# A change to a kernel

A Trainium2 kernel in Tile for eight cores. Each change is traced through the code before it is run; then its result is given, and at the end why.

## The inputs

From the reference program:

~~~python
kernel_name = 'mk_prb_d1_jaxref_r8_49c55d'
_drawn_inputs = setup_float32
def setup_float32(seed: int=0):
    np.random.seed(seed)
    _w = jnp.asarray
    def _L0_attn_setup():
        import jax, jax.numpy as jnp
        import numpy as np
        D_MODEL = 256
        HEADS = 16
        HEAD_DIM = D_MODEL // HEADS
        key = jax.random.key(0)
        k1, k2, k3 = jax.random.split(key, 3)
        B, S = (1, 256)
        x = jax.random.normal(k1, (B, S, D_MODEL), dtype=jnp.float32)
        Wqkv_w = jax.random.normal(k2, (D_MODEL + 2 * HEAD_DIM, D_MODEL), dtype=jnp.float32) * D_MODEL ** (-0.5)
        Wqkv_b = jnp.zeros((D_MODEL + 2 * HEAD_DIM,), dtype=jnp.float32)
        out_w = jax.random.normal(k3, (D_MODEL, D_MODEL), dtype=jnp.float32) * D_MODEL ** (-0.5)
        out_b = jnp.zeros((D_MODEL,), dtype=jnp.float32)
        return {'x': x, 'Wqkv_w': Wqkv_w, 'Wqkv_b': Wqkv_b, 'out_w': out_w, 'out_b': out_b}
    _L0_attn_in = _L0_attn_setup()
    def _L0_ffn_setup():
        import jax, jax.numpy as jnp
        import numpy as np
        D_MODEL = 256
        FFN_HIDDEN = 256
        N_EXPERTS = 16
        TOP_K = 4
        key = jax.random.key(0)
        k1, k2, k3, k4, k5 = jax.random.split(key, 5)
        scale = 1.0 / np.sqrt(D_MODEL)
        x = jax.random.normal(k1, (2, 512, D_MODEL), dtype=jnp.float32)
        w_router = jax.random.normal(k2, (N_EXPERTS, D_MODEL), dtype=jnp.float32) * scale
        w_gate = jax.random.normal(k3, (N_EXPERTS, D_MODEL, FFN_HIDDEN), dtype=jnp.float32) * scale
        w_up = jax.random.normal(k4, (N_EXPERTS, D_MODEL, FFN_HIDDEN), dtype=jnp.float32) * scale
        w_down = jax.random.normal(k5, (N_EXPERTS, FFN_HIDDEN, D_MODEL), dtype=jnp.float32) * (1.0 / np.sqrt(FFN_HIDDEN))
        return {'x': x, 'w_router': w_router, 'w_gate': w_gate, 'w_up': w_up, 'w_down': w_down}
    _L0_ffn_in = _L0_ffn_setup()
    _d = {'L0_attn_x': _L0_attn_in['x'], 'L0_attn_Wqkv_w': _L0_attn_in['Wqkv_w'], 'L0_attn_Wqkv_b': _L0_attn_in['Wqkv_b'], 'L0_attn_out_w': _L0_attn_in['out_w'], 'L0_attn_out_b': _L0_attn_in['out_b'], 'L0_ffn_w_router': _L0_ffn_in['w_router'], 'L0_ffn_w_gate': _L0_ffn_in['w_gate'], 'L0_ffn_w_up': _L0_ffn_in['w_up'], 'L0_ffn_w_down': _L0_ffn_in['w_down']}
    _x0 = _d['L0_attn_x']
    _d['L0_attn_x'] = jax.random.normal(jax.random.fold_in(jax.random.key(0), 1), (8, 256, 256), dtype=_x0.dtype)
    del _x0
    return _d
def setup_float32(seed=0):
    import zlib
    import numpy as np
    out = dict(_drawn_inputs(seed))
    spreads = {'L0_attn_Wqkv_b': (0.0, 0.1), 'L0_attn_out_b': (0.0, 0.1)}
    factors = {}
    for name, (base, spread) in spreads.items():
        noise = np.random.default_rng([zlib.crc32(name.encode()), seed]).standard_normal(out[name].shape)
        drawn = base * np.exp(spread * noise) if base else spread * noise
        out[name] = jnp.asarray(drawn.astype(out[name].dtype))
    for name, factor in factors.items():
        out[name] = (out[name] * factor).astype(out[name].dtype)
    return out
def setup_inputs():
    return {k: jnp.asarray(v).astype(jnp.bfloat16) for k, v in setup_float32(0).items()}
~~~

## The kernel

This version passes the check below.

~~~python
from concourse import mybir
import concourse.bass as bass
from concourse.masks import make_identity
from concourse.replica_groups import get_cc_xor_peer_info
ACT = mybir.ActivationFunctionType
OP = mybir.AluOpType
ET = mybir.EngineType
BF = mybir.dt.bfloat16
F32 = mybir.dt.float32
U32 = mybir.dt.uint32
ALL8 = ("core_a", "core_b", "hbm")
NE = 16
N_TANH = 6
N_SPLIT = 3
def input_shard_spec():
    return {"L0_attn_x": (ALL8, None, None)}
def route_to_rank0(arm, rank):
    first = arm.logical - arm.logical % 8
    return get_cc_xor_peer_info(first + rank, rank, node_id_4=arm.node_id_4)
def arrivals_at_rank0(arm):
    return sum(route_to_rank0(arm, r).peer_dma_mask.bit_count() for r in range(1, 8))
def kernel(tc, ins, outs):
    nc = tc.nc
    out = outs[0]
    x = ins["L0_attn_x"]
    wqkv, bqkv = ins["L0_attn_Wqkv_w"], ins["L0_attn_Wqkv_b"]
    wo, bo = ins["L0_attn_out_w"], ins["L0_attn_out_b"]
    wr = ins["L0_ffn_w_router"]
    wg, wu, wd = ins["L0_ffn_w_gate"], ins["L0_ffn_w_up"], ins["L0_ffn_w_down"]
    with (
        tc.tile_pool(name="const", bufs=1) as cp,
        tc.tile_pool(name="work", bufs=3) as wp,
        tc.tile_pool(name="safe", bufs=1) as sp,
        tc.tile_pool(name="ps", bufs=6, space=bass.MemoryType.PSUM) as ps,
        tc.tile_pool(name="psacc", bufs=1, space=bass.MemoryType.PSUM) as pacc,
    ):
        def bank(shape, dt=F32):
            return ps.tile(shape, dt, name="bank", tag="bank")
        x_sb = cp.tile([128, 2, 256], BF, name="x_sb")
        nc.sync.dma_start(out=x_sb[:], in_=x[0].rearrange("(n p) d -> p n d", p=128))
        wq_sb = cp.tile([128, 2, 256], BF, name="wq_sb")
        nc.scalar.dma_start(out=wq_sb[:], in_=wqkv[0:256, :].rearrange("(n p) d -> p n d", p=128))
        wkv_sb = cp.tile([32, 256], BF, name="wkv_sb")
        nc.sync.dma_start(out=wkv_sb[:], in_=wqkv[256:288, :])
        bq_pad = cp.tile([1, 20, 32], BF, name="bq_pad")
        nc.vector.memset(bq_pad[:], 0.0)
        nc.sync.dma_start(out=bq_pad[:, 16:20, 0:16], in_=bqkv[256:272].rearrange("(o r) -> o r", o=1).unsqueeze(1).broadcast_to([1, 4, 16]))
        wr_sb = cp.tile([16, 256], BF, name="wr_sb")
        nc.scalar.dma_start(out=wr_sb[:], in_=wr[:, :])
        nc.scalar.dma_start(out=bq_pad[:, 0:16, 0:16], in_=bqkv[0:256].rearrange("(o h r) -> o h r", o=1, h=16))
        W = {}
        wo_sb = cp.tile([128, 2, 256], BF, name="wo_sb")
        groups = [(0, 1), (1, 2), (2, 4), (4, 6), (6, 8), (8, 10), (10, 12), (12, 14), (14, 16)]
        for a, b in groups:
            for nm, src in (("g", wg), ("u", wu), ("d", wd)):
                t = cp.tile([128, b - a, 2, 256], BF, name=f"w{nm}{a}")
                nc.sync.dma_start(out=t[:], in_=src[a:b].rearrange("e (k p) h -> p e k h", p=128))
                for e in range(a, b):
                    W[nm, e] = t[:, e - a]
            if a == 2:
                nc.sync.dma_start(out=wo_sb[:], in_=wo[:, :].rearrange("(n p) d -> p n d", p=128))
        warm = cp.tile([128, 256], BF, name="warm")
        nc.vector.memset(warm[:], 0.0)
        ident = cp.tile([128, 128], BF, name="ident")
        bv_row = cp.tile([1, 16], BF, name="bv_row")
        bo_row = cp.tile([1, 256], BF, name="bo_row")
        with tc.manual_schedule(engines={ET.Pool, ET.Activation}):
            make_identity(nc, ident[:])
            nc.gpsimd.dma_start(out=bv_row[:], in_=bqkv[272:288].rearrange("(o e) -> o e", o=1))
            nc.gpsimd.dma_start(out=bo_row[:], in_=bo[:].rearrange("(o e) -> o e", o=1))
            nc.scalar.preload_act_table_set("sqrt_and_others")
        ones = cp.tile([128, 128], BF, name="ones")
        nc.vector.memset(ones[:], 1.0)
        wqT = cp.tile([128, 2, 16, 32], BF, name="wqT")
        nc.vector.memset(wqT[:], 0.0)
        wkT = cp.tile([128, 2, 4, 32], BF, name="wkT")
        nc.vector.memset(wkT[:], 0.0)
        lg = cp.tile([128, 2, 20], F32, name="lg")
        nc.vector.memset(lg[:], 3.0e38)
        c = cp.tile([128, 2, 4, 32], BF, name="c")
        nc.gpsimd.memset(c[:], 0.0)
        V = cp.tile([128, 2, 17], BF, name="V")
        nc.gpsimd.memset(V[:, :, 16:17], 1.0)
        st = cp.tile([128, 2, 6], F32, name="st")
        mv = cp.tile([128, 2, 2], F32, name="mv")
        rstd = cp.tile([128, 2], F32, name="rstd")
        eps = cp.tile([128, 1], F32, name="eps")
        nc.gpsimd.memset(eps[:], 1e-5)
        xn = cp.tile([128, 2, 256], BF, name="xn")
        xT = cp.tile([128, 2, 256], BF, name="xT")
        xnT = cp.tile([128, 2, 256], BF, name="xnT")
        wrT = cp.tile([128, 2, 16], BF, name="wrT")
        wvT = cp.tile([128, 2, 16], BF, name="wvT")
        bcol = cp.tile([128, 5], F32, name="bcol")
        w1 = cp.tile([128, 16], F32, name="w1")
        m8 = cp.tile([128, 2, 8], F32, name="m8")
        rep = cp.tile([128, 2, 20], F32, name="rep")
        nb = cp.tile([128, 2], F32, name="nb")
        ex = cp.tile([128, 2, 16], F32, name="ex")
        mk = cp.tile([128, 2, 16], F32, name="mk")
        em = cp.tile([128, 2, 16], F32, name="em")
        sm = cp.tile([128, 2], F32, name="sm")
        rs = cp.tile([128, 2], F32, name="rs")
        cT = cp.tile([128, 256], BF, name="cT")
        qT = cp.tile([128, 4, 256], BF, name="qT")
        kT = cp.tile([128, 256], BF, name="kT")
        P0 = cp.tile([128, 16, 256], BF, name="P0")
        P1 = cp.tile([128, 16, 128], BF, name="P1")
        P0v = P0[:].rearrange("p (j i) q -> p i j q", i=4)
        P1v = P1[:].rearrange("p (j i) q -> p i j q", i=4)
        ctx = cp.tile([128, 2, 256], BF, name="ctx")
        Z = cp.tile([128, 2, 16], F32, name="Z")
        flag = cp.tile([1, 1], F32, name="flag")
        woT = cp.tile([128, 2, 256], BF, name="woT")
        ctxT = cp.tile([128, 2, 256], BF, name="ctxT")
        acc = [pacc.tile([128, 256], F32, name=f"acc{n}") for n in range(2)]
        G, H, CB, XC = {}, {}, {}, {}
        def transposes(src, ks=(0, 1)):
            t = bank([128, 2, 256], BF)
            for k in ks:
                for n in range(2):
                    nc.tensor.transpose(t[:, k, n * 128 : (n + 1) * 128], src[:, n, k * 128 : (k + 1) * 128], ident[:])
            return t
        def keep_warm(count, n=256):
            for _ in range(count):
                nc.tensor.matmul(acc[0][:, 0:n], lhsT=warm[:, 0:128], rhs=warm[:, 0:n], start=True, stop=True)
        def layer_norm():
            for n in range(2):
                nc.vector.bn_stats(out=st[:, n], in_=x_sb[:, n])
                nc.vector.bn_aggr(out=mv[:, n], in_=st[:, n])
            std = cp.tile([128, 2], F32, name="std")
            nc.scalar.activation(std[:], mv[:, :, 1], ACT.Sqrt, bias=eps[:])
            nc.vector.tensor_copy(xT[:], xT_ps[:])
            nc.vector.reciprocal(rstd[:], std[:])
        def normalise():
            for n in range(2):
                nc.vector.tensor_scalar(
                    out=xn[:, n], in0=x_sb[:, n], scalar1=mv[:, n, 0:1], scalar2=rstd[:, n : n + 1],
                    op0=OP.subtract, op1=OP.mult,
                )
        def transpose_xn():
            for n in range(2):
                b = bank([128, 2, 128], BF)
                for k in range(2):
                    nc.tensor.transpose(b[:, k], xn[:, n, k * 128 : (k + 1) * 128], ident[:])
                nc.vector.tensor_copy(xnT[:, :, n * 128 : n * 128 + 128], b[:])
        def seed_acc():
            for n in range(2):
                nc.tensor.matmul(acc[n][:], lhsT=ident[:], rhs=x_sb[:, n], start=True, stop=False)
                nc.tensor.matmul(acc[n][:], lhsT=ones[0:1, :], rhs=bo_row[:], start=False, stop=False)
        def q_weights(m):
            tp = bank([128, 2, 128], BF)
            for k in range(2):
                nc.tensor.transpose(tp[:, k], wq_sb[:, m, k * 128 : (k + 1) * 128], ident[:])
            nc.scalar.activation(wqT[:, :, 8 * m : 8 * m + 8, 0:16], tp[:].rearrange("p k (h r) -> p k h r", r=16), ACT.Copy)
        def kv_weights():
            tp = bank([128, 2, 32], BF)
            for k in range(2):
                nc.tensor.transpose(tp[:, k], wkv_sb[:, k * 128 : (k + 1) * 128], ident[0:32, 0:32])
            nc.scalar.copy(wkT[:, :, :, 0:16], tp[:, :, 0:16].unsqueeze(2).broadcast_to([128, 2, 4, 16]))
            nc.scalar.copy(wvT[:], tp[:, :, 16:32])
        def bias_columns():
            bps = bank([128, 5])
            for j in range(5):
                nc.tensor.matmul(bps[:, j : j + 1], lhsT=bq_pad[:, 4 * j : 4 * j + 4].rearrange("p i r -> p (i r)"), rhs=ones[0:1, 0:1], start=True, stop=True)
            nc.vector.tensor_copy(bcol[:], bps[:])
        def router_weights():
            tp = bank([128, 2, 16], BF)
            for k in range(2):
                nc.tensor.transpose(tp[:, k], wr_sb[:, k * 128 : (k + 1) * 128], ident[0:16, 0:16])
            nc.vector.tensor_copy(wrT[:], tp[:])
        L = {}
        def logits():
            l_ps = bank([128, 3, 16])
            for n in range(2):
                for k in range(2):
                    nc.tensor.matmul(l_ps[:, n], lhsT=xT[:, k, n * 128 : (n + 1) * 128], rhs=wrT[:, k], start=k == 0, stop=k == 1)
            for k in range(2):
                nc.tensor.matmul(l_ps[:, 2], lhsT=ones[:], rhs=wrT[:, k], start=k == 0, stop=k == 1)
            return l_ps
        def router_logits(l_ps):
            nc.vector.tensor_scalar(out=w1[:], in0=l_ps[:, 2], scalar1=-1.0, scalar2=None, op0=OP.mult)
            for n in range(2):
                nc.vector.scalar_tensor_tensor(out=lg[:, n, 0:16], in0=w1[:], scalar=mv[:, n, 0:1], in1=l_ps[:, n], op0=OP.mult, op1=OP.add)
        def top4():
            for n in range(2):
                nc.vector.max(out=m8[:, n], in_=lg[:, n])
            nc.vector.scalar_tensor_tensor(out=nb[:], in0=m8[:, :, 4], scalar=-1.0, in1=rstd[:], op0=OP.mult, op1=OP.mult)
            for n in range(2):
                nc.scalar.activation(ex[:, n], lg[:, n, 0:16], ACT.Exp, bias=nb[:, n : n + 1], scale=rstd[:, n : n + 1])
                nc.vector.match_replace(out=rep[:, n], in_to_replace=m8[:, n], in_values=lg[:, n], imm_value=-3.0e38)
            nc.vector.tensor_tensor(out=mk[:], in0=rep[:, :, 0:16], in1=lg[:, :, 0:16], op=OP.not_equal)
        def weights_of_experts():
            for n in range(2):
                nc.vector.scalar_tensor_tensor(out=em[:, n], in0=ex[:, n], scalar=1.0, in1=mk[:, n], op0=OP.mult, op1=OP.mult, accum_out=sm[:, n : n + 1])
            nc.vector.reciprocal(rs[:], sm[:])
            for n in range(2):
                nc.vector.tensor_scalar(
                    out=c[:, n, :, 0:16], in0=em[:, n].unsqueeze(1).broadcast_to([128, 4, 16]), scalar1=rs[:, n : n + 1], scalar2=None, op0=OP.mult
                )
        def transpose_c():
            ct_ps = bank([128, 2, 128], BF)
            for n in range(2):
                nc.tensor.transpose(ct_ps[:, n], c[:, n].rearrange("p g e -> p (g e)"), ident[:])
            return ct_ps
        def coeff_rows(ct_ps):
            nc.vector.tensor_copy(cT[:], ct_ps[:].rearrange("e n t -> e (n t)"))
        def coeff(e):
            cb = wp.tile([128, 256], BF, name="cb", bufs=4)
            nc.vector.stream_shuffle(out=cb[:].bitcast(U32), in_=cT[:].bitcast(U32), mask=[e] * 32)
            CB[e] = cb
        def scaled_x(e):
            if e not in CB:
                coeff(e)
            xc = wp.tile([128, 2, 256], BF, name="xc", bufs=4)
            nc.gpsimd.tensor_tensor(out=xc[:], in0=xnT[:], in1=CB[e][:].unsqueeze(1).broadcast_to([128, 2, 256]), op=OP.mult)
            XC[e] = xc
        def gate_up(e):
            g, u = bank([128, 2, 256]), bank([128, 2, 256])
            for dst, nm, src in ((g, "g", xnT), (u, "u", XC.get(e, xnT))):
                for m in range(2):
                    for k in range(2):
                        nc.tensor.matmul(dst[:, m], lhsT=W[nm, e][:, k, m * 128 : m * 128 + 128], rhs=src[:, k], start=k == 0, stop=k == 1)
            G[e] = (g, u)
        def glu(e, post=None):
            g, u = G[e]
            s = wp.tile([128, 2, 256], BF, name="s")
            h = wp.tile([128, 2, 256], BF, name="h", bufs=5)
            if e < N_TANH:
                a = wp.tile([128, 2, 256], BF, name="a")
                nc.scalar.activation(s[:], g[:], ACT.Tanh, scale=0.5)
                nc.vector.scalar_tensor_tensor(out=a[:], in0=s[:], scalar=1.0, in1=g[:], op0=OP.add, op1=OP.mult)
                if post:
                    post()
                nc.vector.scalar_tensor_tensor(out=h[:], in0=u[:], scalar=0.5, in1=a[:], op0=OP.mult, op1=OP.mult)
            else:
                nc.scalar.activation(s[:], g[:], ACT.Silu)
                nc.vector.tensor_tensor(out=h[:], in0=s[:], in1=u[:], op=OP.mult)
            H[e] = h
        def scale_h(e):
            hc = wp.tile([128, 2, 256], BF, name="hc")
            nc.vector.tensor_tensor(out=hc[:], in0=H[e][:], in1=CB[e][:].unsqueeze(1).broadcast_to([128, 2, 256]), op=OP.mult)
            H[e] = hc
        def down(e):
            for n in range(2):
                for k in range(2):
                    nc.tensor.matmul(acc[n][:], lhsT=H[e][:, k, n * 128 : n * 128 + 128], rhs=W["d", e][:, k], start=False, stop=False)
        def gate_up_half(e, n):
            t = slice(n * 128, n * 128 + 128)
            gu = bank([128, 2, 2, 128])
            for q, (nm, src) in enumerate((("g", xnT), ("u", XC[e]))):
                for m in range(2):
                    for k in range(2):
                        nc.tensor.matmul(gu[:, q, m], lhsT=W[nm, e][:, k, m * 128 : m * 128 + 128], rhs=src[:, k, t], start=k == 0, stop=k == 1)
            s = wp.tile([128, 2, 128], BF, name="s2")
            h = wp.tile([128, 2, 128], BF, name="h2")
            nc.scalar.activation(s[:], gu[:, 0], ACT.Silu)
            nc.vector.tensor_tensor(out=h[:], in0=s[:], in1=gu[:, 1], op=OP.mult)
            H[e, n] = h
        def down_half(e, n):
            for k in range(2):
                nc.tensor.matmul(acc[n][:], lhsT=H[e, n][:, k], rhs=W["d", e][:, k], start=False, stop=e == NE - 1 and k == 1)
        def kv():
            b = bank([128, 512])
            k_ps, v_ps = b[:, 0:256], b[:, 256:288].rearrange("p (n r) -> p n r", n=2)
            for k in range(2):
                nc.tensor.matmul(k_ps, lhsT=wkT[:, k].rearrange("p i r -> p (i r)"), rhs=xnT[:, k], start=k == 0, stop=k == 1)
            for n in range(2):
                for k in range(2):
                    nc.tensor.matmul(v_ps[:, n], lhsT=xnT[:, k, n * 128 : (n + 1) * 128], rhs=wvT[:, k], start=k == 0, stop=False)
                nc.tensor.matmul(v_ps[:, n], lhsT=ones[0:1, :], rhs=bv_row[:], start=False, stop=True)
            nc.vector.tensor_scalar(out=kT[:], in0=k_ps, scalar1=bcol[:, 4:5], scalar2=None, op0=OP.add)
            nc.scalar.copy(V[:, :, 0:16], v_ps)
        def q_proj(j):
            q_ps = bank([128, 256]) if j < 2 else acc[j - 2]
            for k in range(2):
                nc.tensor.matmul(q_ps[:], lhsT=wqT[:, k, 4 * j : 4 * j + 4].rearrange("p i r -> p (i r)"), rhs=xnT[:, k], start=k == 0, stop=k == 1)
            if j % 2 == 0:
                nc.vector.tensor_scalar(out=qT[:, j], in0=q_ps[:], scalar1=bcol[:, j : j + 1], scalar2=None, op0=OP.add)
            else:
                nc.scalar.activation(qT[:, j], q_ps[:], ACT.Identity, bias=bcol[:, j : j + 1])
        def scores(rnd, half):
            ii = (2 * half, 2 * half + 1)
            sps = {i: bank([128, 512]) for i in ii}
            if rnd < 2:
                for jj in range(2):
                    for i in ii:
                        r = slice(32 * i, 32 * i + 32)
                        nc.tensor.matmul(sps[i][:, jj * 256 : jj * 256 + 256], lhsT=kT[r, 0:128], rhs=qT[r, 2 * rnd + jj], start=True, stop=True)
                for i in ii:
                    nc.scalar.activation(P0v[:, i, 2 * rnd : 2 * rnd + 2], sps[i][:].rearrange("p (j q) -> p j q", j=2), ACT.Exp, scale=0.25)
                d = P0v[:, 2 * half : 2 * half + 2, 2 * rnd : 2 * rnd + 2, 0:128]
                nc.gpsimd.affine_select(out=d, in_=d, pattern=[[0, 2], [0, 2], [1, 128]], compare_op=OP.is_ge, fill=0.0, base=0, channel_multiplier=-1)
            else:
                for j in range(4):
                    for i in ii:
                        r = slice(32 * i, 32 * i + 32)
                        nc.tensor.matmul(sps[i][:, j * 128 : j * 128 + 128], lhsT=kT[r, 128:256], rhs=qT[r, j, 128:256], start=True, stop=True)
                for i in ii:
                    o = P1v[:, i]
                    nc.scalar.activation(o, sps[i][:].rearrange("p (j q) -> p j q", j=4), ACT.Exp, scale=0.25)
                    nc.gpsimd.affine_select(out=o, in_=o, pattern=[[0, 4], [1, 128]], compare_op=OP.is_ge, fill=0.0, base=0, channel_multiplier=-1)
        def check_sums():
            bad = wp.tile([128, 2], BF, name="bad")
            junk = wp.tile([128, 2, 16], F32, name="junk")
            for i, (lim, op) in enumerate(((1e-20, OP.max), (1e20, OP.min))):
                nc.vector.scalar_tensor_tensor(out=junk[:], in0=Z[:], scalar=lim, in1=Z[:], op0=op, op1=OP.not_equal, accum_out=bad[:, i : i + 1])
            return bad
        def raise_flag(bad):
            f_ps = bank([1, 1])
            for i in range(2):
                nc.tensor.matmul(f_ps[:], lhsT=ones[:, 0:1], rhs=bad[:, i : i + 1], start=i == 0, stop=i == 1)
            nc.vector.tensor_copy(flag[:], f_ps[:])
        def safe_attention():
            for n in range(2):
                w = 128 * (n + 1)
                for j in range(4):
                    S = sp.tile([128, 4, 256], F32, name="S")
                    for i in range(4):
                        r = slice(32 * i, 32 * i + 32)
                        b = bank([128, 256])
                        nc.tensor.matmul(b[:, 0:w], lhsT=qT[r, j, n * 128 : n * 128 + 128], rhs=kT[r, 0:w], start=True, stop=True)
                        nc.vector.tensor_copy(S[:, i, 0:w], b[:, 0:w])
                    d = S[:, :, w - 128 : w]
                    nc.gpsimd.affine_select(out=d, in_=d, pattern=[[0, 4], [-1, 128]], compare_op=OP.is_ge, fill=-3.0e38, base=0, channel_multiplier=1)
                    mx = sp.tile([128, 4], F32, name="mx")
                    nc.vector.reduce_max(mx[:], S[:, :, 0:w], axis=mybir.AxisListType.X)
                    nc.vector.tensor_tensor(out=S[:, :, 0:w], in0=S[:, :, 0:w], in1=mx[:].unsqueeze(2).broadcast_to([128, 4, w]), op=OP.subtract)
                    P = sp.tile([128, 4, 256], BF, name="P")
                    nc.scalar.activation(P[:, :, 0:w], S[:, :, 0:w], ACT.Exp, scale=0.25)
                    z = sp.tile([128, 4], F32, name="z")
                    nc.vector.reduce_sum(z[:], P[:, :, 0:w], axis=mybir.AxisListType.X)
                    pt = bank([128, 4, 2, 128], BF)
                    for i in range(4):
                        for k in range(n + 1):
                            nc.tensor.transpose(pt[:, i, k], P[:, i, k * 128 : k * 128 + 128], ident[:])
                    PT = sp.tile([128, 4, 2, 128], BF, name="PT")
                    nc.vector.tensor_copy(PT[:, :, 0 : n + 1], pt[:, :, 0 : n + 1])
                    cx = bank([128, 4, 16])
                    for i in range(4):
                        for k in range(n + 1):
                            nc.tensor.matmul(cx[:, i], lhsT=PT[:, i, k], rhs=V[:, k, 0:16], start=k == 0, stop=k == n)
                    nc.vector.reciprocal(z[:], z[:])
                    nc.vector.tensor_tensor(
                        out=ctx[:, n, 64 * j : 64 * j + 64].rearrange("p (i r) -> p i r", i=4), in0=cx[:],
                        in1=z[:].unsqueeze(2).broadcast_to([128, 4, 16]), op=OP.mult,
                    )
        def attend(n):
            cx = bank([128, 16, 17])
            for h in range(16):
                nc.tensor.matmul(cx[:, h], lhsT=P0[:, h, n * 128 : n * 128 + 128], rhs=V[:, 0], start=True, stop=n == 0)
                if n == 1:
                    nc.tensor.matmul(cx[:, h], lhsT=P1[:, h], rhs=V[:, 1], start=False, stop=True)
            rz = wp.tile([128, 16], F32, name="rz")
            nc.vector.tensor_copy(Z[:, n], cx[:, :, 16])
            nc.vector.reciprocal(rz[:], Z[:, n])
            nc.vector.tensor_tensor(
                out=ctx[:, n].rearrange("p (h r) -> p h r", h=16), in0=cx[:, :, 0:16],
                in1=rz[:].unsqueeze(2).broadcast_to([128, 16, 16]), op=OP.mult,
            )
        def out_weights():
            t = transposes(wo_sb)
            nc.scalar.copy(woT[:], t[:])
        def context():
            t = transposes(ctx)
            nc.scalar.copy(ctxT[:], t[:])
        def out_proj():
            for n in range(2):
                for k in range(2):
                    nc.tensor.matmul(acc[n][:], lhsT=ctxT[:, k, n * 128 : n * 128 + 128], rhs=woT[:, k], start=False, stop=False)
        mine = [cp.tile([128, 256], BF, name=f"mine{n}") for n in range(2)]
        every = [cp.tile([128, 7, 256], BF, name=f"every{n}") for n in range(2)]
        for n in range(2):
            nc.gpsimd.memset(every[n][:], 0.0)
        with tc.manual_schedule(engines={ET.PE, ET.Activation, ET.DVE, ET.Pool}):
            keep_warm(10)
            xT_ps = transposes(x_sb)
            layer_norm()
            keep_warm(2)
            q_weights(0)
            kv_weights()
            nc.scalar.preload_act_table_set("exp_and_others")
            router_weights()
            normalise()
            keep_warm(2)
            l_ps = logits()
            keep_warm(2)
            router_logits(l_ps)
            transpose_xn()
            q_weights(1)
            bias_columns()
            keep_warm(2)
            top4()
            kv()
            q_proj(0)
            q_proj(1)
            weights_of_experts()
            gate_up(0)
            ct_ps = transpose_c()
            def rows():
                coeff_rows(ct_ps)
                coeff(1)
            glu(0, rows)
            scaled_x(1)
            scores(0, 0)
            q_proj(2)
            q_proj(3)
            coeff(0)
            scale_h(0)
            coeff(2)
            scores(0, 1)
            scaled_x(2)
            gate_up(1)
            glu(1, lambda: coeff(3))
            scores(1, 0)
            scaled_x(3)
            seed_acc()
            scores(1, 1)
            gate_up(2)
            down(0)
            scores(2, 0)
            glu(2, lambda: coeff(4))
            down(1)
            scores(2, 1)
            scaled_x(4)
            gate_up(3)
            attend(0)
            glu(3, lambda: coeff(5))
            down(2)
            attend(1)
            scaled_x(5)
            gate_up(4)
            bad = check_sums()
            glu(4, lambda: coeff(6))
            scaled_x(6)
            out_weights()
            down(3)
            raise_flag(bad)
            gate_up(5)
            glu(5, lambda: coeff(7))
            scaled_x(7)
            down(4)
            scaled_x(8)
            reg = nc.values_load(flag[:].bitcast(mybir.dt.int32))
            with tc.If(reg != 0):
                safe_attention()
            down(5)
            context()
            for e in range(N_TANH, NE - N_SPLIT):
                gate_up(e)
                glu(e)
                if e == N_TANH:
                    out_proj()
                else:
                    down(e - 1)
                for f in (e + 3,) if e < NE - N_SPLIT - 1 else range(e + 3, NE):
                    scaled_x(f)
            lag = [lambda: down(NE - N_SPLIT - 1)]
            for n in range(2):
                for e in range(NE - N_SPLIT, NE):
                    gate_up_half(e, n)
                    lag.append(lambda e=e, n=n: down_half(e, n))
                    if len(lag) > 2:
                        lag.pop(0)()
            for f in lag:
                f()
        with tc.collective(replica_groups=[list(range(8))], shared_outs=[every[0][:], every[1][:]], sems=2) as cc:
            for n in range(2):
                nc.scalar.copy(mine[n][:], acc[n][:])
            for arm in tc.SwitchCoreId([ET.Pool]):
                rank = arm.logical % 8
                if rank == 0:
                    cc.wait_entry_barrier(synchronizes=[])
                for n in range(2):
                    if rank:
                        peer = route_to_rank0(arm, rank)
                        cc.remote_dma(
                            every[n][:, rank - 1], mine[n][:], remote_sem=cc.sems[n],
                            pid=peer.peer_pid, routing_id=peer.peer_routing_id, dma_engine_mask=peer.peer_dma_mask,
                        )
                    else:
                        cc.wait_inc(cc.sems[n], arrivals_at_rank0(arm), acquire=[every[n][:]])
        for n in range(2):
            t = slice(n * 128, n * 128 + 128)
            nc.sync.dma_start(out=out[1:8, t, :].rearrange("r p d -> p r d"), in_=every[n][:])
            nc.scalar.dma_start(out=out[0, t, :], in_=mine[n][:])
~~~

## The check

Each version is built for the chip and then run in the instruction-level simulator with its race detector on. The run must end, and the outputs must be finite and agree with the reference within bounds. A version can fail by a data race, a semaphore race, a deadlock, NaN or inf, wrong values, a read of memory that it has not written, or a refusal by the build. The simulator fills memory that was never written with NaN and refuses most reads of bytes that still belong to an earlier tile. Tile gives a tile its slot at its first write; tiles of one tag take their slots in the order in which the code first writes them, while other ready work may be reordered; a deadlock over slots is found when the kernel is built. The race detector takes semaphore waits and drains, with what follows from them, as order. Queue order serves between TensorE's matmuls and transposes, except in the row-tile case below; on another engine it does not order a compute instruction's write after an earlier compute instruction's read, whatever the distance. It also counts as data races, when nothing orders them, two engines on one PSUM bank and 32-partition quadrant, reads included; two matmuls from different row tiles of one tiling mode into one bank and quadrant; and two Pool instructions in which different Q7 cores both read or both write the same 16 partitions, the cores being counted from each operand's start partition. A wait on an engine's compute instruction covers its earlier compute instructions. Most reads of SBUF or PSUM bytes last written under another tensor's name are refused, padding included.

## Change 1, to the kernel above

~~~diff
--- before.py
+++ after.py
@@ -11,7 +11,10 @@
 ALL8 = ("core_a", "core_b", "hbm")
 NE = 16
 N_TANH = 6
-N_SPLIT = 3
+N_SPLIT = 5
+AHEAD = {6: (9, 10), 7: (11,), 8: (12, 13), 9: (14,), 10: (15,)}
+N_LAST = 2
+PIECES = ((0, 128), (0, 64), (64, 128))
 def input_shard_spec():
     return {"L0_attn_x": (ALL8, None, None)}
 def route_to_rank0(arm, rank):
@@ -206,13 +209,13 @@
         def coeff_rows(ct_ps):
             nc.vector.tensor_copy(cT[:], ct_ps[:].rearrange("e n t -> e (n t)"))
         def coeff(e):
-            cb = wp.tile([128, 256], BF, name="cb", bufs=4)
+            cb = wp.tile([128, 256], BF, name="cb", bufs=8)
             nc.vector.stream_shuffle(out=cb[:].bitcast(U32), in_=cT[:].bitcast(U32), mask=[e] * 32)
             CB[e] = cb
         def scaled_x(e):
             if e not in CB:
                 coeff(e)
-            xc = wp.tile([128, 2, 256], BF, name="xc", bufs=4)
+            xc = wp.tile([128, 2, 256], BF, name="xc", bufs=8)
             nc.gpsimd.tensor_tensor(out=xc[:], in0=xnT[:], in1=CB[e][:].unsqueeze(1).broadcast_to([128, 2, 256]), op=OP.mult)
             XC[e] = xc
         def gate_up(e):
@@ -252,14 +255,20 @@
                 for m in range(2):
                     for k in range(2):
                         nc.tensor.matmul(gu[:, q, m], lhsT=W[nm, e][:, k, m * 128 : m * 128 + 128], rhs=src[:, k, t], start=k == 0, stop=k == 1)
-            s = wp.tile([128, 2, 128], BF, name="s2")
-            h = wp.tile([128, 2, 128], BF, name="h2")
+            s = wp.tile([128, 2, 128], BF, name="s2", bufs=4)
+            h = wp.tile([128, 2, 128], BF, name="h2", bufs=6)
             nc.scalar.activation(s[:], gu[:, 0], ACT.Silu)
             nc.vector.tensor_tensor(out=h[:], in0=s[:], in1=gu[:, 1], op=OP.mult)
             H[e, n] = h
         def down_half(e, n):
             for k in range(2):
-                nc.tensor.matmul(acc[n][:], lhsT=H[e, n][:, k], rhs=W["d", e][:, k], start=False, stop=e == NE - 1 and k == 1)
+                nc.tensor.matmul(acc[n][:], lhsT=H[e, n][:, k], rhs=W["d", e][:, k], start=False, stop=e == (NE - 1 if n == 0 else NE - N_LAST - 1) and k == 1)
+        def down_quarter(e, b):
+            t = slice(64 * b, 64 * b + 64)
+            for k in range(2):
+                nc.tensor.matmul(
+                    last[b][t], lhsT=H[e, 1][:, k, t], rhs=W["d", e][:, k], start=e == NE - N_LAST and k == 0, stop=e == NE - 1 and k == 1
+                )
         def kv():
             b = bank([128, 512])
             k_ps, v_ps = b[:, 0:256], b[:, 256:288].rearrange("p (n r) -> p n r", n=2)
@@ -368,10 +377,11 @@
             for n in range(2):
                 for k in range(2):
                     nc.tensor.matmul(acc[n][:], lhsT=ctxT[:, k, n * 128 : n * 128 + 128], rhs=woT[:, k], start=False, stop=False)
-        mine = [cp.tile([128, 256], BF, name=f"mine{n}") for n in range(2)]
-        every = [cp.tile([128, 7, 256], BF, name=f"every{n}") for n in range(2)]
-        for n in range(2):
-            nc.gpsimd.memset(every[n][:], 0.0)
+        mine = [cp.tile([128, 256], BF, name=f"mine{i}") for i in range(3)]
+        every = [cp.tile([128, 7, 256], BF, name=f"every{i}") for i in range(3)]
+        for t in every:
+            nc.gpsimd.memset(t[:], 0.0)
+        base = cp.tile([128, 256], F32, name="base")
         with tc.manual_schedule(engines={ET.PE, ET.Activation, ET.DVE, ET.Pool}):
             keep_warm(10)
             xT_ps = transposes(x_sb)
@@ -396,13 +406,13 @@
             q_proj(1)
             weights_of_experts()
             gate_up(0)
+            scores(0, 0)
             ct_ps = transpose_c()
             def rows():
                 coeff_rows(ct_ps)
                 coeff(1)
             glu(0, rows)
             scaled_x(1)
-            scores(0, 0)
             q_proj(2)
             q_proj(3)
             coeff(0)
@@ -418,8 +428,8 @@
             scores(1, 1)
             gate_up(2)
             down(0)
+            glu(2, lambda: coeff(4))
             scores(2, 0)
-            glu(2, lambda: coeff(4))
             down(1)
             scores(2, 1)
             scaled_x(4)
@@ -442,45 +452,59 @@
             down(4)
             scaled_x(8)
             reg = nc.values_load(flag[:].bitcast(mybir.dt.int32))
-            with tc.If(reg != 0):
+            with tc.If(reg != 0, preferred_fallthrough_block=False):
                 safe_attention()
-            down(5)
-            context()
+            nc.scalar.preload_act_table_set("silu_and_others")
             for e in range(N_TANH, NE - N_SPLIT):
                 gate_up(e)
                 glu(e)
                 if e == N_TANH:
+                    down(5)
+                    context()
                     out_proj()
                 else:
                     down(e - 1)
-                for f in (e + 3,) if e < NE - N_SPLIT - 1 else range(e + 3, NE):
+                for f in AHEAD[e]:
                     scaled_x(f)
+            split = range(NE - N_SPLIT, NE)
             lag = [lambda: down(NE - N_SPLIT - 1)]
             for n in range(2):
-                for e in range(NE - N_SPLIT, NE):
+                for e in split:
                     gate_up_half(e, n)
-                    lag.append(lambda e=e, n=n: down_half(e, n))
-                    if len(lag) > 2:
+                    if len(lag) == 2:
                         lag.pop(0)()
+                    if n == 0 or e < NE - N_LAST:
+                        lag.append(lambda e=e, n=n: down_half(e, n))
+                    if n == 1 and e == NE - N_SPLIT:
+                        for f in lag[:-1]:
+                            f()
+                        del lag[:-1]
+                        nc.scalar.copy(mine[0][:], acc[0][:])
             for f in lag:
                 f()
-        with tc.collective(replica_groups=[list(range(8))], shared_outs=[every[0][:], every[1][:]], sems=2) as cc:
-            for n in range(2):
-                nc.scalar.copy(mine[n][:], acc[n][:])
+            last = [bank([128, 256]) for _ in range(2)]
+            for b in range(2):
+                down_quarter(NE - 2, b)
+            nc.scalar.copy(base[:], acc[1][:])
+            for b in range(2):
+                down_quarter(NE - 1, b)
+                t = slice(64 * b, 64 * b + 64)
+                nc.vector.tensor_tensor(out=mine[1 + b][t], in0=last[b][t], in1=base[t], op=OP.add)
+        with tc.collective(replica_groups=[list(range(8))], shared_outs=[t[:] for t in every], sems=3) as cc:
             for arm in tc.SwitchCoreId([ET.Pool]):
                 rank = arm.logical % 8
                 if rank == 0:
                     cc.wait_entry_barrier(synchronizes=[])
-                for n in range(2):
+                for i, (p0, p1) in enumerate(PIECES):
                     if rank:
                         peer = route_to_rank0(arm, rank)
                         cc.remote_dma(
-                            every[n][:, rank - 1], mine[n][:], remote_sem=cc.sems[n],
+                            every[i][p0:p1, rank - 1], mine[i][p0:p1], remote_sem=cc.sems[i],
                             pid=peer.peer_pid, routing_id=peer.peer_routing_id, dma_engine_mask=peer.peer_dma_mask,
                         )
                     else:
-                        cc.wait_inc(cc.sems[n], arrivals_at_rank0(arm), acquire=[every[n][:]])
-        for n in range(2):
-            t = slice(n * 128, n * 128 + 128)
-            nc.sync.dma_start(out=out[1:8, t, :].rearrange("r p d -> p r d"), in_=every[n][:])
-            nc.scalar.dma_start(out=out[0, t, :], in_=mine[n][:])
+                        cc.wait_inc(cc.sems[i], arrivals_at_rank0(arm), acquire=[every[i][p0:p1]])
+        for i, (p0, p1) in enumerate(PIECES):
+            t = slice((i > 0) * 128 + p0, (i > 0) * 128 + p1)
+            nc.sync.dma_start(out=out[1:8, t, :].rearrange("r p d -> p r d"), in_=every[i][p0:p1])
+            nc.scalar.dma_start(out=out[0, t, :], in_=mine[i][p0:p1])
~~~

### Trace

1. Hunks in order.
 - Constants: `N_SPLIT = 5`, `AHEAD`, `N_LAST = 2`, `PIECES`.
 - Tags `cb` and `xc` go from 4 to 8 slots, `s2` to 4, `h2` to 6.
 - `down_half` changes its `stop`. `down_quarter` is new and writes `last[b]` at partitions 0:64 or 64:128.
 - `mine` and `every` become three tiles each, and `base` is a new F32 tile.
 - `scores(0, 0)` moves ahead of `transpose_c`, and `glu(2)` ahead of `scores(2, 0)`.
 - `tc.If` gets a keyword. A Silu table preload is added. `down(5)` and `context()` move behind `glu(6)`.
 - The tail is rebuilt: a new lag, an early copy of `acc[0]`, then quarters and adds.
 - The collective has three semaphores and three pieces, and the output DMAs follow `PIECES`.

2. Does every expert get its scaled input before use? `scaled_x` 1 to 8 precede the loop. The loop runs e = 6..10 and `AHEAD` yields 9, 10, 11, 12, 13, 14, 15, each once. `gate_up(9)` comes after trip 6 and `gate_up(10)` after it too. The split experts 11..15 are all issued by trip 10. No `XC[e]` lookup misses.

3. `xc` slots, 8. Tiles 1..8 fill them; 9 takes the slot of 1, 10 that of 2, 11 of 3, 12 of 4, 13 of 5, 14 of 6, 15 of 7. At trip 9 the slot of 6 is wanted, and its reader `gate_up(6)` is already earlier on TensorE. At trip 10 the same holds for `gate_up(7)`. Tiles 11..15 must survive both halves of the split, and no `xc` is written after 15, so they do.

4. `cb` order is 1, 0, 2, 3, 4, 5, 6, 7, then 8 takes the slot of 1 and 9 that of 0. The readers are `scaled_x(1)` on Pool and `scale_h(0)` on VectorE, both earlier. Later tiles reuse 2 to 7, whose Pool reads are issued before. That leaves no cycle.

5. PSUM around the moved `scores(0, 0)`. Six `bank` slots: `gate_up(0)` holds g and u, the scores hold two, `ct_ps` one, so five are live. The score readers are `nc.scalar.activation(P0v[...])`, now ahead of the Tanh on ScalarE, and they need only kT and qT 0, 1, produced earlier. `ct_ps` is read inside `rows`, before the h operation that frees u, and its transposes wait only for `c` from `weights_of_experts`. The earlier tiles (kv, q0, q1) have readers that wait for nothing later. There is no deadlock here. On Pool the `affine_select` now precedes `scaled_x(1)`, which waits only for CB[1].

6. `glu(2)` before `scores(2, 0)`: Tanh(2) waits for g2, whose matmuls precede `down(0)`. `down(0)` needs the `hc` of expert 0, made by `scale_h(0)` far earlier. The score matmuls come after on TensorE, and glu frees g2 and u2 without them.

7. Behind the `If`: `gate_up(6)`, `glu(6)`, then `down(5)`, `context()`, `out_proj()`. Tag `h` has 5 slots; h6 takes the slot of h1, whose reader `down(1)` is long issued. `ctx` is read by `context()` still after `safe_attention`. g6, u6 and the transpose tile are three banks. Trip 7 issues `down(6)`, trip 10 `down(9)`, and `down(10)` starts the lag: no expert is lost or doubled.

8. Is `"silu_and_others"` a real set name? The Trainium skill's table does not list it, and it is only a partial list. The `preferred_fallthrough_block` keyword is likewise decided by code not printed. Both remain a small build risk.

9. The lag, by hand. Start [down10]. n=0: e=11 gives [down10, (11,0)]; e=12 pops down10; e=13 pops (11,0); e=14 pops (12,0); e=15 pops (13,0), leaving [(14,0), (15,0)]. n=1, e=11: pops (14,0), appends (11,1), and the flush issues (15,0), whose stop is true for n=0. The copy of `acc[0]` follows, and nothing writes `acc[0]` afterwards. e=12: length 1, append. e=13: pop (11,1), append. e=14: pop (12,1), no append. e=15: no pop. The final loop issues (13,1) with `NE - N_LAST - 1` = 13 as stop. Experts 14 and 15 of half 1 go to the quarters. Every term is counted once.

10. `h2` slots, 6: tiles (11..15,0), (11,1), then (12,1) takes (11,0), (13,1) takes (12,0), (14,1) takes (13,0), (15,1) takes (14,0). All those `down_half` calls are issued by n=1, e=11, before (12,1) is written. `s2` is read at once by the multiply.

11. `down_quarter`: lhsT is [128, 64] and the output `last[b][t]` is 64 partitions by 256 F32, 1 KiB, one bank. For b=1 the output starts at partition 64, a legal column tile. K is 128, so the row tile does not vary. Could a start in one group clear the other? `last[0]` and `last[1]` are two live tiles in separate banks, and each starts only at e=14, k=0. The four matmuls of a group sum correctly.

12. Slots for `last`: both first writes come behind the ten gu tiles. Those are freed by Silu and multiply, which wait on nothing later, and only two slots are held.

13. The add: `in0=last[b][t]` in PSUM, `in1=base[t]` in SBUF, out `mine[1 + b][t]`, all on the same 64 partitions. Only one tensor input is in PSUM, which is the limit the Trainium skill sets in "PSUM — Partial Sum Buffer". `base` is written whole from `acc[1]` after its stop. VectorE reading bank `last[0]` while TensorE writes `last[1]` touches different banks. A same-bank neighbour, gu read by ScalarE then VectorE, is ordered through `s`.

14. Are unwritten bytes read? `mine[1]` is written on 0:64 and `mine[2]` on 64:128. Both the remote DMA and the output DMA slice `p0:p1`, exactly those. `every[i]` is zeroed in full, and the reads use the same slice. Output rows: piece 0 is 0:128, piece 1 128:192, piece 2 192:256. Complete and disjoint.

15. Collective: each piece has its own `cc.sems[i]`, and `arrivals_at_rank0(arm)` is summed over the seven senders per piece. Different pieces cannot feed one wait. Whether a 64-partition transfer still gives one arrival per mask bit is decided by unseen code; 64 does divide by any power of two up to 16. The unacquired halves of `every[1]` and `every[2]` are never read afterwards. The mine writes moved outside the block but are still ordinary tile writes before Pool's sends.

16. Space: the added SBUF is about 14 KiB against weights of 48 KiB and probabilities of 12 KiB, far under the limit. PSUM stays at 6 + 2 banks.

17. Weighing: no certain fault was found. The riskiest new access is `last[b][t]` with `start=e == NE - N_LAST and k == 0`, closed by `last = [bank([128, 256]) for _ in range(2)]`, which gives each quarter its own bank. Residual doubt lies with the builder: the table name, the keyword and the arrival count of half-width sends. The forecast is a pass.

Verdict before the run: it passes the check (chance of passing: 84 in 100).

### Result

The version passed the check.

## Why change 1 passed

A near version deadlocked:

~~~text
concourse.bass_interp.DeadlockException: Deadlock detected!
Tile xc_1120 (needed by I-1121, InstTensorTensor from kernel.py::218) is waiting for a slot of tag 'xc' (without tag= or offset=, a tile's tag is its name) of pool 'work' (bufs=4); all of that tag's slots are held by xc_1068, xc_1090, xc_1112, xc_1116.
If the tiles on a line above must be live at the same time, raise bufs= for their tag or give some of them another tag.
Core 0, ins I-1187, InstMatmult from kernel.py::256 deadlocked waiting for instruction I-1121, InstTensorTensor from kernel.py::218 to complete in instruction I-1187
[cut]
~~~

From that version to this one:

~~~diff
--- before.py
+++ after.py
@@ -13,4 +13,5 @@
 N_TANH = 6
 N_SPLIT = 5
+AHEAD = {6: (9, 10), 7: (11,), 8: (12, 13), 9: (14,), 10: (15,)}
 N_LAST = 2
 PIECES = ((0, 128), (0, 64), (64, 128))
@@ -209,5 +210,5 @@
             nc.vector.tensor_copy(cT[:], ct_ps[:].rearrange("e n t -> e (n t)"))
         def coeff(e):
-            cb = wp.tile([128, 256], BF, name="cb", bufs=4)
+            cb = wp.tile([128, 256], BF, name="cb", bufs=8)
             nc.vector.stream_shuffle(out=cb[:].bitcast(U32), in_=cT[:].bitcast(U32), mask=[e] * 32)
             CB[e] = cb
@@ -215,5 +216,5 @@
             if e not in CB:
                 coeff(e)
-            xc = wp.tile([128, 2, 256], BF, name="xc", bufs=4)
+            xc = wp.tile([128, 2, 256], BF, name="xc", bufs=8)
             nc.gpsimd.tensor_tensor(out=xc[:], in0=xnT[:], in1=CB[e][:].unsqueeze(1).broadcast_to([128, 2, 256]), op=OP.mult)
             XC[e] = xc
@@ -406,4 +407,5 @@
             weights_of_experts()
             gate_up(0)
+            scores(0, 0)
             ct_ps = transpose_c()
             def rows():
@@ -412,5 +414,4 @@
             glu(0, rows)
             scaled_x(1)
-            scores(0, 0)
             q_proj(2)
             q_proj(3)
@@ -428,6 +429,6 @@
             gate_up(2)
             down(0)
+            glu(2, lambda: coeff(4))
             scores(2, 0)
-            glu(2, lambda: coeff(4))
             down(1)
             scores(2, 1)
@@ -452,16 +453,17 @@
             scaled_x(8)
             reg = nc.values_load(flag[:].bitcast(mybir.dt.int32))
-            with tc.If(reg != 0):
+            with tc.If(reg != 0, preferred_fallthrough_block=False):
                 safe_attention()
-            down(5)
-            context()
+            nc.scalar.preload_act_table_set("silu_and_others")
             for e in range(N_TANH, NE - N_SPLIT):
                 gate_up(e)
                 glu(e)
                 if e == N_TANH:
+                    down(5)
+                    context()
                     out_proj()
                 else:
                     down(e - 1)
-                for f in (e + 3,) if e < NE - N_SPLIT - 1 else range(e + 3, NE):
+                for f in AHEAD[e]:
                     scaled_x(f)
             split = range(NE - N_SPLIT, NE)
~~~

The version holds because tag `xc` now has enough slots for the split phase, which reads each scaled input twice. With `N_SPLIT = 5`, the tiles of experts 11 to 15 are read by `gate_up_half(e, 0)` and again by `gate_up_half(e, 1)`, and all five n=0 calls come first on TensorE. Five `xc` tiles must therefore be live together. `bufs=8` keeps the line right: tile 15 takes the slot of tile 7, whose reader `gate_up(7)` is already issued.

The near version had `bufs=4`. Its message says `xc_1120` waits while `xc_1068, xc_1090, xc_1112, xc_1116` hold all four slots, and I-1187, an `InstMatmult`, waits for I-1121. By count these are likely tile 15 and tiles 11 to 14. Tile 15 needs the slot of tile 11, whose last reader is `gate_up_half(11, 1)`, queued behind `gate_up_half(15, 0)`, which needs tile 15.

The rule comes from the message: tiles that must be live at the same time need that many slots. In the first kernel `N_SPLIT = 3` kept only 13, 14 and 15 live, so four slots sufficed. `cb` is read once per scaled input and needs no such room. Spreading the writes with `AHEAD` while keeping four slots would leave five live tiles (not run).

On a chip. No chip run of this version is shown, and a pass in the simulator leaves that open.

The trace in hindsight. Step 3 decided it: it places tile 15 in the slot of tile 7 and keeps "11..15" through both halves, the point on which the near version broke. Step 16 is slightly off: "The added SBUF is about 14 KiB". The additions are cb 2048, xc 4096, s2 512, h2 1536, mine 512, every 3584 and base 1024 bytes, 13312 in all, or 13 KiB; nothing turns on it. Step 17 names `last[b][t]` as the riskiest access, though the near version shows the slot count was the sharper risk. Steps 8 and 15 rested on unprinted code. The pass settles for build and simulator that the set name, the keyword and the arrival counts of 64-partition sends are accepted.

To carry over. When more experts are computed in two passes over the same scaled inputs, count the tiles that stay live from the first pass to the second and compare that count with `bufs` of their tag.
